# A change to a kernel

A Trainium2 kernel in raw Bass. Each change is traced through the code before it is run; then its result is given, and at the end why.

## The inputs

From the reference program:

~~~python
kernel_name = 'mk_flamingo_gated_d1_seqx_r4_0e168e'
~~~

The reference program's inputs, by name, type and shape:

~~~text
x: float32 [4, 1024, 256]
ctx_1024: float32 [4, 77, 256]
mask_BxS2_if1: int32 [4, 77]
g_xattn: float32 [1]
g_ffn: float32 [1]
L0_xattn_Wq: float32 [256, 256]
L0_xattn_Wk: float32 [256, 256]
L0_xattn_Wv: float32 [256, 256]
L0_xattn_Wo: float32 [256, 256]
L0_ffn_Wr: float32 [48, 256]
L0_ffn_W1: float32 [48, 4, 256, 256]
L0_ffn_b1: float32 [48, 4, 256]
L0_ffn_W2: float32 [48, 4, 256, 64]
L0_ffn_b2: float32 [48, 4, 64]
~~~

## The kernel

This version passes the check below. Parts that the changes do not touch are left out, as marked.

~~~python
from contextlib import ExitStack
import concourse.bass as bass
from concourse import mybir
F32 = mybir.dt.float32
BF16 = mybir.dt.bfloat16
I32 = mybir.dt.int32
U32 = mybir.dt.uint32
ALU = mybir.AluOpType
ACT = mybir.ActivationFunctionType
AX = mybir.AxisListType
one = bass.ds
P = 128
B, N, D = 4, 1024, 256
NK = 77
H, DK = 16, 16
DV = DK + 1
E, S, M, KO = 48, 4, 256, 64
KC = D // P
TOK = B * N
NT = TOK // P
CAP = int(1.5 * TOK / E)
EPS = 1e-5
HH = H // KC
FLAT = HH * NK
BANKS = ((0, 5), (5, 10), (10, 16))
CH = 124
NCH = -(-FLAT // CH)
# ... lines 28 to 35 stand in the diff
MASKED = -1e30
TAKEN = -3e38
GROUPS = ((0, 4), (4, 8), (8, 10))
PIECES = (((0, 5),), ((5, 8), (8, 10)), ((10, 16),))
# ... lines 40 to 47 stand in the diff
V_CTX = V_BIAS + B + KC
V_KEYS = V_CTX + HH
V_VALUES = V_KEYS + 2 * B
# ... lines 51 to 59 stand in the diff
    return a, n, a // NK, (a + n - 1) // NK - a // NK + 1
def there(k, lag):
    return not isinstance(k, int) or 0 <= k - lag < NT
def past(t, back):
    return not isinstance(t, int) or t >= back
def apart(eng, s, value):
# ... lines 66 to 71 stand in the diff
    out_rows = out.rearrange("b n d -> (b n) d")
    with ExitStack() as ctx:
        def sb(name, shape, dt=F32):
            return ctx.enter_context(nc.sbuf_tensor(name, shape, dt))
        score_ps = ctx.enter_context(nc.psum_tensor("score_ps", [P, 4, 512], F32))
        bank = [ctx.enter_context(nc.psum_tensor(f"bank{i}", [P, 512], F32)) for i in range(4)]
# ... lines 78 to 87 stand in the diff
        xg_in = [ctx.enter_context(nc.semaphore(f"xg_in{i}")) for i in range(4)]
        xall = sb("xall", [P, NT, D])
        wq, wk, wv, wo = (sb(n, [P, KC, D]) for n in ("wq", "wk", "wv", "wo"))
        kblk = sb("kblk", [P, B * KC, FLAT])
# ... lines 92 to 97 left out
        ident = sb("ident", [P, P])
        ident16 = sb("ident16", [P, P], BF16)
        head_of = sb("head_of", [P, HH])
        minus_half = sb("minus_half", [P, 1])
        gate_in = sb("gate_in", [P, 2])
        filler = sb("filler", [1, 4])
        gate = sb("gate", [P, 2])
        xn = sb("xn", [P, 2, D])
        xT = sb("xT", [P, 2, KC, P])
        qT = sb("qT", [P, 2, KC, P])
        prob = sb("prob", [P, 2, H * NK])
        probT = sb("probT", [P, 2, KC * NCH, P])
# ... lines 110 to 116 left out
        after = B * D + KC * B * NK
# ... lines 118 to 120 left out
        top = sb("top", [P, 2, H])
        den = sb("den", [P, 2, H])
        o_sb = sb("o_sb", [P, 2, D])
# ... lines 124 to 137 stand in the diff
        slot_of = sb("slot_of", [P, E], U32)
        pick = sb("pick", [P, W], U32)
        meta = sb("meta", [P, W, 2])
# ... lines 141 to 160 stand in the diff
        pv_psum, lg_psum = score_ps[:, 3, 0:H * DV], score_ps[:, 3, H * DV:H * DV + P]
        h_psum = [score_ps[:, 2 * v:2 * v + 2, :].rearrange("p a (m t) -> p (a m) t", t=P) for v in range(2)]
        def block_ps(q):
            c, i = divmod(q, NCH)
            _, n, _, nh = chunk(i)
# ... lines 166 to 172 left out
        def _(sp):
            def load_x(b, u):
                sp.dma_start(xpairs[:, 4 * b:4 * b + 4, u, :],
                             x[b, u * HALF:(u + 1) * HALF, :].rearrange("(j p) d -> p j d", p=P)
                             ).then_inc(x_in[2 * b + u], 16)
            def load_weights(e, i):
                sp.dma_start(w1[i][:], W1[one(e, 1)][0].rearrange("s (p c) m -> p s c m", c=KC)).then_inc(w_in[i], 16)
                sp.dma_start(w2[i][:], W2[one(e, 1)][0].rearrange("s (p c) k -> p s c k", c=2)).then_inc(w_in[i], 16)
                sp.dma_start(b2r[i][:], b2[one(e, 1)].rearrange("a s k -> a (s k)").broadcast_to([P, D])
                             ).then_inc(w_in[i], 16)
            def store_normed(b, j, u):
                sp.wait_ge(s["x2_ready"], 8 * b + 2 * j + u + 1)
                sp.dma_start(normed[one((8 * b + j + 4 * u) * P, P)], x2[:, u, :]).then_inc(x2_stored[u], 16)
            sp.dma_start(ctx_sb, ctx_in.rearrange("b k d -> k b d")).then_inc(s["ctx_in"], 16)
# ... lines 187 to 193 stand in the diff
            with sp.Fori(0, B) as b:
                with sp.Fori(0, 4) as j:
                    store_normed(b, j, 0)
                    store_normed(b, j, 1)
                for u in range(2):
                    sp.dma_start(out[one(b, 1)][0][u * HALF:(u + 1) * HALF].rearrange("(j p) d -> p j d", p=P),
                                 xpairs[:, one(4 * b, 4), u, :]).then_inc(s["out_stored"], 16)
# ... lines 201 to 205 left out
            sp.wait_ge(s["out_stored"], 16 * 2 * B)
        @block.gpsimd
        def _(pool):
            made = [0]
            def make(ins):
                made[0] += 1
                ins.then_inc(s["consts"], 1)
                pool.wait_ge(s["consts"], made[0])
            def affine(t, compare, fill, base, pattern, channel):
                make(pool.affine_select(out=t, in_=t, compare_op=compare, fill=fill, base=base, pattern=pattern,
                                        channel_multiplier=channel))
# ... lines 217 to 220 left out
            make(pool.memset(head_of[:], 1.0))
            affine(head_of[:], ALU.is_ge, 0.0, 0, [[-DK, HH]], 1)
# ... lines 223 to 229 stand in the diff
            for b in range(B):
# ... lines 231 to 273 stand in the diff
                pool.indirect_dma_start(meta[:, i, :], None, table,
                                        bass.IndirectOffsetOnAxis(ap=pick[:, i:i + 1], axis=0)
                                        ).then_inc(meta_in[i], 16)
            def gather_tokens(e, uses, i):
                pool.wait_ge(meta_in[i], apart(pool, s, 16 * uses + 16))
                if past(e, 4):
                    pool.wait_ge(s["xg_ps"], apart(pool, s, e - 3))
# ... lines 281 to 283 left out
            def scatter(e, i):
                pool.wait_ge(s["yo_ready"], apart(pool, s, e + 1))
                if past(e, 1):
                    pool.wait_ge(s["scattered"], apart(pool, s, 16 * e))
                pool.indirect_dma_start(out_rows, bass.IndirectOffsetOnAxis(ap=meta[:, i, 0:1].bitcast(U32), axis=0),
                                        yo[:, i % 2, :], None, compute_op=ALU.add).then_inc(s["scattered"], 16)
            def expert(it, i, last):
                e = W * it + i
                if not last or i + AHEAD < W:
                    gather_tokens(e + AHEAD, it + (i + AHEAD) // W, (i + AHEAD) % W)
                scatter(e, i)
# ... lines 295 to 308 stand in the diff
                for i in range(W):
# ... lines 310 to 312 left out
            pool.wait_ge(s["scattered"], 16 * E)
        @block.vector
        def _(dve):
            prep = [0]
            def link(ins):
                prep[0] += 1
                ins.then_inc(s["v_prep"], 1)
# ... lines 320 to 331 left out
            dve.wait_ge(s["consts"], C_HEADS)
# ... lines 333 to 344 left out
            for q in range(KC * NCH):
                _, n, _, nh = chunk(q % NCH)
                link(dve.tensor_copy(vblk[0:n, :, q, 0:nh * DV], block_ps(q)))
            dve.wait_ge(s["p_prep"], 5)
            link(dve.tensor_copy(wrT[:], bank[2][:, 0:KC * E].rearrange("p (c e) -> p c e", c=KC)))
            link(dve.tensor_copy(b1T[:].rearrange("p n c -> p c n"),
# ... lines 351 to 375 stand in the diff
                    dve.tensor_tensor(p[:, 0:H - 1, :].rearrange("p (q h) k -> p q h k", q=3), sc,
                                      top[:, v, 0:H - 1].rearrange("p (q h a) -> p q h a", q=3, a=1)
# ... lines 378 to 534 stand in the diff
                dve.wait_ge(s["xg_ps"], e + 1)
                dve.tensor_copy(xgT[:, v, :, :], bank[2][:, D * v:D * v + D].rearrange("p (c t) -> p c t", c=KC)
# ... lines 537 to 559 left out
        def _(act):
            for dst, src in ((mask_row, mask.rearrange("(a b) k -> a b k", a=1).broadcast_to([P, B, NK])),
# ... lines 562 to 566 left out
                act.dma_start(dst, src, allow_slow_non_contiguous=True).then_inc(s["small_in"], 16)
            act.preload_act_table(ACT.Exp)
            act.wait_ge(s["small_in"], 16 * 6)
            act.activation(gate[:], gate_in[:], ACT.Tanh).then_inc(s["a_prep"], 1)
            act.wait_ge(s["p_prep"], 2)
            act.wait_ge(s["consts"], C_HEADS)
            keys = kblk[:].rearrange("p (b c) (h k) -> p b c h k", c=KC, h=HH)
# ... lines 574 to 579 stand in the diff
                    act.activation(dst[:, v, :, :], src.rearrange("p (c t) -> p c t", c=KC), ACT.Copy, scale=scale
                                   ).then_inc(s[done], 1)
                def probs_out(g):
                    t, v = k - DLAG, (u + DLAG) % 2
                    q0, q1 = GROUPS[g]
# ... lines 585 to 590 stand in the diff
                    probs_out(0)
                    probs_out(1)
                if there(k, TLAG):
                    turn_out(k - TLAG, (u + TLAG) % 2, "q_ps", q_psum, qT, "q_sb", DK ** -0.5)
                if there(k, DLAG):
                    probs_out(2)
                if there(k, OLAG):
                    turn_out(k - OLAG, (u + OLAG) % 2, "oT_ps", ot_ps, oT, "oT_sb")
                if there(k, GLAG):
                    turn_out(k - GLAG, (u + GLAG) % 2, "x2T_ps", xt_ps, x2T, "x2T_sb")
                if there(k, SLAG):
# ... lines 602 to 612 stand in the diff
            for k in range(2 * FIRST_PAIR):
                step(k, k % 2)
            with act.Fori(FIRST_PAIR, LAST_PAIR) as n:
                for u in range(2):
# ... lines 617 to 630 stand in the diff
                for m in range(NM):
                    act.wait_ge(s["h_ps"], 2 * e + m // 4 + 1)
                    if m == 0 and past(e, 2):
                        act.wait_ge(s["y2_ps"], e - 1)
                    act.activation(hT[:, i % 2, m, :], h_psum[i % 2][:, m, :], ACT.Gelu,
                                   bias=b1T[:].rearrange("p n c -> p (n c)")[:, one(NM * e + m, 1)]
                                   ).then_inc(s["h_act"], 1)
            for i in range(W):
                expert(0, i)
# ... lines 640 to 646 stand in the diff
            pe.wait_ge(s["consts"], C_SHIFTED)
# ... lines 648 to 666 left out
            for q in range(KC * NCH):
                a, n, h0, nh = chunk(q % NCH)
                for h in range(nh):
                    at = CH - (NK * (h0 + h) - a)
# ... lines 671 to 682 left out
            pe.wait_ge(s["consts"], C_ALL)
            def turn(dst, src, v, done):
                for c in range(KC):
                    mm = pe.transpose(dst[:, c * P:(c + 1) * P], src[:, v, c * P:(c + 1) * P], ident[:])
                mm.then_inc(s[done], 1)
            def turn_probs(k, u, g):
# ... lines 689 to 696 left out
                for q in range(q0, q1):
                    a, n, _, _ = chunk(q % NCH)
# ... lines 699 to 701 left out
            def step(k, u):
                if there(k, SLAG):
# ... lines 704 to 708 left out
                    for q, pieces in enumerate(PIECES):
                        first, n = BANKS[q][0], (BANKS[q][1] - BANKS[q][0]) * NK
# ... lines 711 to 719 left out
                if there(k, TLAG):
                    t, v = k - TLAG, (u + TLAG) % 2
                    pe.wait_ge(s["xn_ready"], t + 1)
                    if there(k, GLAG + 1):
                        pe.wait_ge(s["x2T_sb"], k - GLAG)
# ... lines 725 to 744 left out
                if there(k, DLAG):
# ... lines 746 to 749 left out
                    if there(k, GLAG + 1):
                        pe.wait_ge(s["lg_sb"], k - GLAG)
                    for q in range(KC * NCH):
                        _, n, h0, nh = chunk(q % NCH)
# ... lines 754 to 758 left out
                if there(k, GLAG):
                    t, v = k - GLAG, (u + GLAG) % 2
                    pe.wait_ge(s["x2_ready"], t + 1)
# ... lines 762 to 770 left out
                if there(k, GLAG):
                    t, v = k - GLAG, (u + GLAG) % 2
                    pe.wait_ge(s["x2T_sb"], t + 1)
                    if past(t, 1):
                        pe.wait_ge(s["lg_sb"], t)
                    if there(k, DLAG):
                        pe.wait_ge(s["o_ready"], k - DLAG + 1)
# ... lines 778 to 783 left out
            with pe.Fori(FIRST_PAIR, LAST_PAIR) as n:
                for u in range(2):
                    step(2 * n + u, u)
# ... lines 787 to 793 stand in the diff
                    pe.wait_ge(s["xg_sb"], e - 1)
                for c in range(KC):
                    mm = pe.transpose(bank[2][:, D * (i % 2) + c * P:D * (i % 2) + (c + 1) * P], xg[i % 4][:, c::2],
# ... lines 797 to 855 left out
~~~

## The check

Each version is built for the chip and then run in the instruction-level simulator with its race detector on. The run must end, and the outputs must be finite and agree with the reference within bounds. A version can fail by a data race, a semaphore race, a deadlock, NaN or inf, wrong values, a read of memory that it has not written, or a refusal by the build. The simulator fills memory that was never written with NaN and refuses most reads of bytes that still belong to an earlier tile. The race detector takes semaphore waits and drains, with what follows from them, as order. Queue order serves between TensorE's matmuls and transposes, except in the row-tile case below; on another engine it does not order a compute instruction's write after an earlier compute instruction's read, whatever the distance. It also counts as data races, when nothing orders them, two engines on one PSUM bank and 32-partition quadrant, reads included; two matmuls from different row tiles of one tiling mode into one bank and quadrant; and two Pool instructions in which different Q7 cores both read or both write the same 16 partitions, the cores being counted from each operand's start partition. A wait on an engine's compute instruction covers its earlier compute instructions. Most reads of SBUF or PSUM bytes last written under another tensor's name are refused, padding included.

## Change 1, to the kernel above

~~~diff
--- before.py
+++ after.py
@@ -28,8 +28,15 @@
 HALF = N // 2
 G2 = 64
 LP = G2 + E
+LT = 4
+GT = LT // 2
+NG = NT // LT
+NL = 2 * NG
+GB = NG // B
+SORT = CAP.bit_length() - 1
 ROUNDS = CAP // 8
-NL = 2 * B
+RS = ROUNDS // LT
+STEPS = NG * LT
 W = 8
 LOOPS = E // W
 NM = S * 2
@@ -40,8 +47,7 @@
 WIDE = 5
 TLAG, SLAG, DLAG, OLAG, GLAG = 1, 2, 3, 4, 5
 FIRST_PAIR, LAST_PAIR = 4, NT // 2
-PICK = 14
-LAST_STEP = PICK + (B - 1) * 8
+PICK = GLAG + LT
 META = 6
 AHEAD = 3
 V_BIAS = 3
@@ -51,9 +57,10 @@
 V_BLOCKS = V_VALUES + KC * NCH
 V_PARAMS = V_BLOCKS + 2
 C_IDENT, C_SHIFTED, C_HEADS, C_ALL = 2, 4, 7, 14
+C_MERGE = C_ALL + 16
 A_GATE = 1
 A_KEYS = A_GATE + HH
-MERGE_MAX, MERGE_PLACE, MERGE_TABLE = 38, 70, 74
+MERGE_LIM, MERGE_PLACE, MERGE_SUM = 21, 49, 52
 def chunk(i):
     a = CH * i
     n = min(CH, FLAT - a)
@@ -66,6 +73,10 @@
     value = value if isinstance(value, int) else eng.to_reg(value)
     eng.wait_ge(s["ready"], 1)
     return value
+def sort_stage(dve, a, b, n, w):
+    av, bv = (t[:, 0:n * CAP].rearrange("p (m t w) -> p m t w", t=2, w=w) for t in (a, b))
+    return (dve.tensor_tensor(bv[:, :, 0, :], av[:, :, 0, :], av[:, :, 1, :], ALU.max),
+            dve.tensor_tensor(bv[:, :, 1, :], av[:, :, 0, :], av[:, :, 1, :], ALU.min))
 def build(nc, x, ctx_in, mask, g_xattn, g_ffn, Wq, Wk, Wv, Wo, Wr, W1, b1, W2, b2, out):
     normed = nc.dram_tensor("normed", [TOK, D], F32, kind="Internal").ap()
     table = nc.dram_tensor("table", [E * NL * CAP, 2], F32, kind="Internal").ap()
@@ -78,10 +89,10 @@
         names = """ready ctx_in wts_in small_in consts v_prep a_prep p_prep
             stat1 aggr1 var1 rstd1 xn_ready xT_ps xT_sb q_ps q_sb s_ps top_done s_sub p_exp pt_ps pt_sb pv_ps den_done
             o_ready oT_ps oT_sb y_ps x1_ready stat2 aggr2 var2 rstd2 x2_ready x2T_ps x2T_sb lg_ps lg_sb
-            work_ready eight places taken filed out_stored merge exp_done turn table_stored slots_ready
+            loaded eight places taken filed out_stored premerge ids_done merge exp_done turn table_stored slots_ready
             picked xg_ps xg_sb h_ps h_act y2_ps yb_done yo_ready scattered""".split()
         s = {n: ctx.enter_context(nc.semaphore(n)) for n in names}
-        x_in = [ctx.enter_context(nc.semaphore(f"x_in{i}")) for i in range(NL)]
+        x_in = [ctx.enter_context(nc.semaphore(f"x_in{i}")) for i in range(2 * B)]
         x2_stored = [ctx.enter_context(nc.semaphore(f"x2_stored{i}")) for i in range(2)]
         w_in = [ctx.enter_context(nc.semaphore(f"w_in{i}")) for i in range(W)]
         meta_in = [ctx.enter_context(nc.semaphore(f"meta_in{i}")) for i in range(W)]
@@ -124,14 +135,16 @@
         oT = sb("oT", [P, 2, KC, P])
         x2 = sb("x2", [P, 2, D])
         x2T = sb("x2T", [P, 2, KC, P])
-        ln1 = [sb(f"ln1_{n}", [P, 2, w]) for n, w in (("st", 6), ("mv", 2), ("var", 1), ("rstd", 1))]
-        ln2 = [sb(f"ln2_{n}", [P, 2, w]) for n, w in (("st", 6), ("mv", 2), ("var", 1), ("rstd", 1))]
-        logit = sb("logit", [LP, HALF])
-        work = sb("work", [LP, HALF])
-        m8 = sb("m8", [LP, 2, 8])
-        i8 = sb("i8", [LP, 2, 8], U32)
-        lval = sb("lval", [LP, B * ROUNDS, 8])
-        lidx = sb("lidx", [LP, B * ROUNDS, 8], U32)
+        ln1 = [sb(f"ln1_{n}", [P, 2, w]) for n, w in (("st", 6), ("mv", 2), ("var", 1), ("rstd", 2))]
+        ln2 = [sb(f"ln2_{n}", [P, 2, w]) for n, w in (("st", 6), ("mv", 2), ("var", 1), ("rstd", 2))]
+        logit = sb("logit", [LP, GB * GT * P])
+        work = sb("work", [LP, GT * P])
+        m8 = sb("m8", [LP, 2, RS, 8])
+        i8 = sb("i8", [LP, 2, RS, 8], U32)
+        lval = sb("lval", [LP, NG, CAP])
+        lidx = sb("lidx", [LP, NG, CAP], BF16)
+        logit_by_group = logit[:].rearrange("p (h c) -> p h c", h=GB)
+        lval_by_step, lidx_by_step = (a[:].rearrange("p g (s w) -> p (g s) w", s=LT) for a in (lval, lidx))
         w1 = [sb(f"w1_{i}", [P, S, KC, M]) for i in range(W)]
         w2 = [sb(f"w2_{i}", [P, S, 2, KO]) for i in range(W)]
         b2r = [sb(f"b2r_{i}", [P, D]) for i in range(W)]
@@ -141,20 +154,34 @@
         hT = probT[:, :, 0:NM, :]
         xg = [xn[:, 0, :], xn[:, 1, :]] + [qT[:, a].rearrange("p c t -> p (c t)") for a in range(2)]
         xgT, yb, yo = xT, o_sb, x2
-        listbase_i = sb("listbase_i", [E, NL], I32)
-        listbase = sb("listbase", [E, NL])
-        slot_i = lval[0:E].rearrange("p r w -> p (r w)")[:, 0:CAP].bitcast(I32)
-        slot_f = sb("slot_f", [E, CAP])
-        row_i = sb("row_i", [E, 1], I32)
-        row_f = sb("row_f", [E, 1])
-        small = sb("small", [E, 16, NL])
-        free = kblk[0:E].rearrange("p a f -> p (a f)")
-        vals8, ids, flags = (free[:, i * NL * CAP:(i + 1) * NL * CAP].rearrange("p (l c) -> p l c", l=NL)
-                             for i in range(3))
-        sort_a, sort_b = (free[:, 3 * NL * CAP + i * 4 * CAP:3 * NL * CAP + (i + 1) * 4 * CAP] for i in range(2))
-        expo = free[:, 4 * NL * CAP:4 * NL * CAP + CAP]
-        tab = prob[0:E].rearrange("p a f -> p (a f)")[:, 0:NL * CAP * 2].rearrange("p (l c w) -> p l c w", l=NL, w=2)
-        best_of, place_of = sort_a[:, 0:CAP], sort_b[:, 0:CAP]
+        listbase_i = sb("listbase_i", [LP, NG], I32)
+        listbase = sb("listbase", [LP, NG])
+        slot_i = lval[:, 0, :].bitcast(I32)
+        base_i = lval[:, 1, :].bitcast(I32)
+        slot_f = sb("slot_f", [LP, CAP])
+        base_f = sb("base_f", [LP, CAP])
+        both = sb("both", [LP, E])
+        lim = sb("lim", [LP, 2])
+        wz = sb("wz", [LP, 2])
+        counts = sb("counts", [LP, 2, NG])
+        cuts = sb("cuts", [LP, 2, NG])
+        cnt = sb("cnt", [E, 2, NL])
+        cut = sb("cut", [E, 2, NL])
+        run = sb("run", [E, 4, NG + NL])
+        small = sb("small", [E, 3, NL])
+        need, avail, eq = small[:, 0, 0:1], small[:, 1, :], small[:, 2, :]
+        free = kblk[0:LP].rearrange("p a f -> p (a f)")
+        at = [0]
+        def take(n):
+            at[0] += n
+            return free[:, at[0] - n:at[0]]
+        above, at_least, vexp = (take(NG * CAP).rearrange("p (l c) -> p l c", l=NG) for _ in range(3))
+        ahead_a, ahead_b = take(3 * CAP), take(3 * CAP)
+        sort_a, sort_b = take(CAP), take(CAP)
+        lower, expo, place = take(CAP)[0:E], take(CAP)[0:E], take(CAP)
+        best = sort_a[0:E]
+        ids_f = probT[0:LP].rearrange("p a q t -> p (a q t)")[:, 0:NG * CAP].rearrange("p (l c) -> p l c", l=NG)
+        tab = prob[0:LP].rearrange("p a f -> p (a f)")[:, 0:NG * CAP * 2].rearrange("p (l c w) -> p l c w", l=NG, w=2)
         xpairs = xall[:].rearrange("p (n u) d -> p n u d", u=2)
         xt_ps, q_psum = bank[2][:, 0:D], bank[2][:, D:2 * D]
         ot_ps, y_psum = bank[3][:, 0:D], bank[3][:, D:2 * D]
@@ -187,7 +214,7 @@
             load_x(0, 0)
             for dst, src in ((wk, Wk), (wv, Wv), (wq, Wq), (wo, Wo)):
                 sp.dma_start(dst[:], src.rearrange("(k p) n -> p k n", p=P)).then_inc(s["wts_in"], 16)
-            for i in range(1, NL):
+            for i in range(1, 2 * B):
                 load_x(i // 2, i % 2)
             for i in range(W):
                 load_weights(i, i)
@@ -223,7 +250,7 @@
             affine(head_of[:], ALU.is_ge, 0.0, DK - 1, [[DK, HH]], -1)
             make(pool.memset(minus_half[:], -0.5))
             make(pool.memset(logit[:], 0.0))
-            for i, (n, by) in enumerate((("filed", 4), ("taken", 1), ("work_ready", 1), ("ready", 1))):
+            for i, (n, by) in enumerate((("filed", 4), ("taken", 1), ("loaded", 2), ("ready", 1))):
                 pool.memset(filler[:, i:i + 1], 0.0).then_inc(s[n], by)
             make(pool.tensor_copy(ident16[:], ident[:]))
             pool.wait_ge(s["v_prep"], V_BIAS)
@@ -231,43 +258,58 @@
                 make(pool.affine_select(out=bias_tab[:, 2 * b, :], in_=row_bias[:, b, :], compare_op=ALU.is_ge,
                                         fill=MASKED, base=0, pattern=[[-1, NK]], channel_multiplier=1))
             assert made[0] == C_ALL
-            make(pool.iota(listbase_i[:], pattern=[[HALF, NL]], base=0, channel_multiplier=0))
+            make(pool.iota(listbase_i[:], pattern=[[N, B], [GT * P, GB]], base=0, channel_multiplier=0))
+            make(pool.iota(listbase_i[G2:LP], pattern=[[N, B], [GT * P, GB]], base=HALF, channel_multiplier=0))
             make(pool.iota(slot_i, pattern=[[1, CAP]], base=0, channel_multiplier=0))
-            make(pool.iota(row_i[:], pattern=[[0, 1]], base=0, channel_multiplier=NL * CAP))
+            make(pool.memset(base_f[:], 0.0))
+            make(pool.iota(base_i, pattern=[[1, CAP]], base=0, channel_multiplier=NL * CAP))
             make(pool.tensor_copy(listbase[:], listbase_i[:]))
             make(pool.tensor_copy(slot_f[:], slot_i))
-            make(pool.tensor_copy(row_f[:], row_i[:]))
+            make(pool.tensor_copy(base_f[0:E], base_i[0:E]))
+            for t in (both, lim, wz, counts, cuts, run):
+                make(pool.memset(t[:], 0.0))
+            make(pool.tensor_copy(both[0:E], ident[0:E, 0:E]))
+            make(pool.tensor_copy(both[G2:LP], ident[0:E, 0:E]))
+            assert made[0] == C_MERGE
             def rstd(t, u, ln, ready, mid, done):
                 _, mv, var, to = ln
                 pool.wait_ge(s[ready], apart(pool, s, t + 1))
                 pool.tensor_scalar(var[:, u, :], mv[:, u, 1:2], EPS, None, ALU.add).then_inc(s[mid], 1)
-                pool.wait_ge(s[mid], t + 1)
-                pool.tensor_tensor(to[:, u, :], var[:, u, :], minus_half[:], ALU.pow).then_inc(s[done], 1)
-            def file(r, rr):
-                pool.wait_ge(s["places"], r + 1)
-                pool.tensor_copy(lval[:, one(r, 1), :], m8[:, rr:rr + 1, :]).then_inc(s["filed"], 1)
-                pool.tensor_copy(lidx[:, one(r, 1), :], i8[:, rr:rr + 1, :]).then_inc(s["filed"], 1)
-            def step(k, u, picking):
+                pool.wait_ge(s[mid], 2 * t + 1)
+                pool.tensor_tensor(to[:, u, 0:1], var[:, u, :], minus_half[:], ALU.pow).then_inc(s[mid], 1)
+                pool.wait_ge(s[mid], apart(pool, s, 2 * t + 2))
+                pool.tensor_scalar(to[:, u, 1:2], mv[:, u, 0:1], to[:, u, 0:1], -1.0, ALU.mult, ALU.mult
+                                   ).then_inc(s[done], 1)
+            def file(q, v):
+                pool.wait_ge(s["places"], RS * q + RS)
+                pool.tensor_copy(lval_by_step[:, one(q, 1), :], m8[:, v:v + 1].rearrange("p a r w -> p a (r w)")
+                                 ).then_inc(s["filed"], 1)
+                pool.tensor_copy(lidx_by_step[:, one(q, 1), :], i8[:, v:v + 1].rearrange("p a r w -> p a (r w)")
+                                 ).then_inc(s["filed"], 1)
+            def step(k, u):
                 if there(k, 0):
                     rstd(k, u, ln1, "aggr1", "var1", "rstd1")
+                if past(k, PICK + 1):
+                    file(k - PICK - 1, (u + PICK + 1) % 2)
                 if there(k, OLAG):
                     rstd(k - OLAG, (u + OLAG) % 2, ln2, "aggr2", "var2", "rstd2")
-                if picking:
-                    for rr in range(2):
-                        file(2 * (k - PICK) + rr, rr)
-            for k in range(2 * FIRST_PAIR):
-                step(k, k % 2, False)
-            with pool.Fori(FIRST_PAIR, PICK // 2) as n:
+            for k in range(PICK + 1):
+                step(k, k % 2)
+            with pool.Fori((PICK + 1) // 2, LAST_PAIR) as n:
                 for u in range(2):
-                    step(2 * n + u, u, False)
-            with pool.Fori(PICK // 2, LAST_PAIR) as n:
-                for u in range(2):
-                    step(2 * n + u, u, True)
-            for k in range(NT, LAST_STEP):
-                step(k, k % 2, True)
-            with pool.Fori((B - 1) * ROUNDS // 2, B * ROUNDS // 2) as n:
-                for rr in range(2):
-                    file(2 * n + rr, rr)
+                    step(2 * n + u, u)
+            for k in range(NT, NT + GLAG):
+                step(k, k % 2)
+            q = NT + GLAG - PICK - 1
+            file(q, q % 2)
+            assert q + 1 == STEPS - LT
+            for q in range(STEPS - LT, STEPS):
+                file(q, q % 2)
+            pool.wait_ge(s["filed"], 2 * STEPS + 4)
+            pool.tensor_tensor(ids_f, lidx[:], listbase[:].rearrange("p (l a) -> p l a", a=1)
+                               .broadcast_to([LP, NG, CAP]), ALU.add).then_inc(s["ids_done"], 1)
+            pool.wait_ge(s["ids_done"], 1)
+            pool.tensor_copy(tab[:, :, :, 0].bitcast(U32), ids_f).then_inc(s["ids_done"], 1)
             def gather_meta(e, i):
                 pool.tensor_copy(pick[:, i:i + 1], slot_of[:, one(e, 1)]).then_inc(s["picked"], 1)
                 pool.wait_ge(s["picked"], apart(pool, s, e + 1))
@@ -295,14 +337,16 @@
                 if not last or i + META < W:
                     gather_meta(e + META, (i + META) % W)
             pool.wait_ge(s["slots_ready"], 1)
-            pool.wait_ge(s["table_stored"], 16)
+            pool.wait_ge(s["table_stored"], 32)
             for u in range(2):
                 pool.wait_ge(x2_stored[u], 16 * NT // 2)
             pool.wait_ge(s["out_stored"], 16 * 2 * B)
-            for e in range(META):
+            for e in range(AHEAD):
                 gather_meta(e, e)
             for e in range(AHEAD):
                 gather_tokens(e, 0, e)
+            for e in range(AHEAD, META):
+                gather_meta(e, e)
             for i in range(W):
                 expert(0, i, False)
             with pool.Fori(1, LOOPS - 1) as it:
@@ -351,25 +395,43 @@
                                  bank[3][:, 0:2 * E * S].rearrange("p (c n) -> p c n", c=2)))
             assert prep[0] == V_PARAMS
             dve.wait_ge(s["a_prep"], A_GATE)
-            def stats(t, u, ln, stat, aggr):
-                st, mv, _, _ = ln
-                dve.bn_stats(st[:, u, :], xall[:, one(t, 1), :]).then_inc(s[stat], 1)
-                dve.wait_ge(s[stat], apart(dve, s, t + 1))
-                dve.bn_aggr(mv[:, u, :], st[:, u, :]).then_inc(s[aggr], 1)
-            def normalise(t, u, ln, to, rstd, done):
-                dve.wait_ge(s[rstd], t + 1)
-                dve.tensor_scalar(to[:, u:u + 1, :], xall[:, one(t, 1), :], ln[1][:, u, 0:1], ln[3][:, u, :],
-                                  ALU.subtract, ALU.mult).then_inc(s[done], 1)
-            def step(k, u, picking):
+            def load_logits(g):
+                dve.wait_ge(s["lg_sb"], LT * g + LT)
+                dve.wait_ge(s["taken"], ROUNDS * g + 1)
+                dve.tensor_copy(work[:].rearrange("p (a c) -> p a c", a=1), logit_by_group[:, one(g % GB, 1), :]
+                                ).then_inc(s["loaded"], 1)
+            def most_of(q, v, rr, first=False):
+                if first:
+                    dve.wait_ge(s["loaded"], apart(dve, s, q // LT + 3))
+                else:
+                    dve.wait_ge(s["taken"], apart(dve, s, RS * q + rr + 1))
+                if rr == 0:
+                    dve.wait_ge(s["filed"], apart(dve, s, 2 * q + 2))
+                dve.max(m8[:, v, rr, :], work[:]).then_inc(s["eight"], 1)
+            def places_of(q, v, rr):
+                dve.wait_ge(s["eight"], apart(dve, s, RS * q + rr + 1))
+                dve.max_index(i8[:, v, rr, :], m8[:, v, rr, :], work[:]).then_inc(s["places"], 1)
+            def take_out(q, v, rr):
+                dve.wait_ge(s["places"], apart(dve, s, RS * q + rr + 1))
+                dve.match_replace(work[:], m8[:, v, rr, :], work[:], TAKEN).then_inc(s["taken"], 1)
+            def step(k, u):
+                q, vq = k - PICK, (u + PICK) % 2
+                picking = past(k, PICK)
+                first = picking and (u - PICK) % LT == 0
+                t, v = k - SLAG, (u + SLAG) % 2
                 if there(k, SLAG):
-                    t, v = k - SLAG, (u + SLAG) % 2
                     sc = score_ps[:, 0:3, 0:WIDE * NK].rearrange("p q (h k) -> p q h k", h=WIDE)
                     last = score_ps[:, 2:3, WIDE * NK:(WIDE + 1) * NK]
                     p = prob[:, v, :].rearrange("p (h k) -> p h k", k=NK)
                     dve.wait_ge(s["s_ps"], t + 1)
+                    dve.tensor_reduce(top[:, v, H - 1:H], last, AX.X, ALU.max).then_inc(s["top_done"], 1)
                     dve.tensor_reduce(top[:, v, 0:H - 1].rearrange("p (q h) -> p q h", q=3), sc, AX.X, ALU.max
                                       ).then_inc(s["top_done"], 1)
-                    dve.tensor_reduce(top[:, v, H - 1:H], last, AX.X, ALU.max).then_inc(s["top_done"], 1)
+                if first:
+                    load_logits(q // LT)
+                if picking:
+                    most_of(q, vq, 0, first)
+                if there(k, SLAG):
                     dve.wait_ge(s["top_done"], 2 * t + 2)
                     if past(t, 2):
                         dve.wait_ge(s["pt_ps"], 3 * (t - 1))
@@ -378,157 +440,160 @@
                                       .broadcast_to([P, 3, WIDE, NK]), ALU.subtract).then_inc(s["s_sub"], 1)
                     dve.tensor_tensor(p[:, H - 1:H, :], last, top[:, v:v + 1, H - 1:H].broadcast_to([P, 1, NK]),
                                       ALU.subtract).then_inc(s["s_sub"], 1)
+                if picking:
+                    places_of(q, vq, 0)
                 if there(k, 0):
                     if isinstance(k, int) and k < 2:
                         dve.wait_ge(x_in[k], 16)
-                    stats(k, u, ln1, "stat1", "aggr1")
+                    dve.bn_stats(ln1[0][:, u % 2, :], xall[:, one(k, 1), :]).then_inc(s["stat1"], 1)
+                if picking:
+                    take_out(q, vq, 0)
+                if there(k, 0):
+                    dve.wait_ge(s["stat1"], apart(dve, s, k + 1))
+                    dve.bn_aggr(ln1[1][:, u % 2, :], ln1[0][:, u % 2, :]).then_inc(s["aggr1"], 1)
+                if picking:
+                    for rr in (1, 2):
+                        most_of(q, vq, rr)
+                        places_of(q, vq, rr)
+                        take_out(q, vq, rr)
+                    most_of(q, vq, 3)
+                t, v = k - DLAG, (u + DLAG) % 2
                 if there(k, DLAG):
-                    t, v = k - DLAG, (u + DLAG) % 2
                     pv = pv_psum.rearrange("p (h d) -> p h d", d=DV)
                     inverse = den[:, v, :].rearrange("p (h a) -> p h a", a=1)
                     dve.wait_ge(s["pv_ps"], t + 1)
                     dve.reciprocal(inverse, pv[:, :, DK:DV]).then_inc(s["den_done"], 1)
+                if picking:
+                    places_of(q, vq, 3)
+                if there(k, DLAG):
                     dve.wait_ge(s["den_done"], t + 1)
                     if past(t, 2):
                         dve.wait_ge(s["oT_ps"], t - 1)
                     dve.tensor_tensor(o_sb[:, v, :].rearrange("p (h d) -> p h d", d=DK), pv[:, :, 0:DK],
                                       inverse.broadcast_to([P, H, DK]), ALU.mult).then_inc(s["o_ready"], 1)
+                t, v = k - OLAG, (u + OLAG) % 2
                 if there(k, OLAG):
-                    t, v = k - OLAG, (u + OLAG) % 2
                     dve.wait_ge(s["y_ps"], t + 1)
                     dve.scalar_tensor_tensor(out=xall[:, one(t, 1), :], in0=y_psum.rearrange("p (a d) -> p a d", a=1),
                                              scalar=gate[:, 0:1], in1=xall[:, one(t, 1), :], op0=ALU.mult,
                                              op1=ALU.add).then_inc(s["x1_ready"], 1)
+                if picking:
+                    take_out(q, vq, 3)
+                if there(k, OLAG):
                     dve.wait_ge(s["x1_ready"], apart(dve, s, t + 1))
-                    stats(t, v, ln2, "stat2", "aggr2")
-                if there(k, 0):
-                    if past(k, 2):
-                        dve.wait_ge(s["xT_ps"], k - 1)
-                    normalise(k, u, ln1, xn, "rstd1", "xn_ready")
-                if there(k, OLAG):
-                    t, v = k - OLAG, (u + OLAG) % 2
-                    if past(t, 2):
-                        dve.wait_ge(s["x2T_ps"], t - 1)
-                        dve.wait_ge(x2_stored[v], 8 * (t - v))
-                    normalise(t, v, ln2, x2, "rstd2", "x2_ready")
-                if picking:
-                    for rr in range(2):
-                        pick_eight(2 * (k - PICK) + rr, rr)
-            def take_logits(b):
-                dve.wait_ge(s["lg_sb"], 8 * b + 8)
-                if past(b, 1):
-                    dve.wait_ge(s["taken"], ROUNDS * b + 1)
-                dve.tensor_copy(work[:], logit[:]).then_inc(s["work_ready"], 1)
-                dve.wait_ge(s["work_ready"], apart(dve, s, b + 2))
-            def pick_eight(r, rr):
-                if past(r, 1):
-                    dve.wait_ge(s["taken"], apart(dve, s, r + 1))
-                dve.wait_ge(s["filed"], apart(dve, s, 2 * r + 2))
-                dve.max(m8[:, rr, :], work[:]).then_inc(s["eight"], 1)
-                dve.wait_ge(s["eight"], apart(dve, s, r + 1))
-                dve.max_index(i8[:, rr, :], m8[:, rr, :], work[:]).then_inc(s["places"], 1)
-                dve.wait_ge(s["places"], apart(dve, s, r + 1))
-                dve.match_replace(work[:], m8[:, rr, :], work[:], TAKEN).then_inc(s["taken"], 1)
-            for k in range(2 * FIRST_PAIR):
-                step(k, k % 2, False)
-            for i in range(2, NL):
-                dve.wait_ge(x_in[i], 16)
-            with dve.Fori(FIRST_PAIR, PICK // 2) as n:
-                for u in range(2):
-                    step(2 * n + u, u, False)
-            with dve.Fori(0, 2) as b:
-                take_logits(b)
-                with dve.Fori(0, 4) as j:
-                    for u in range(2):
-                        step(8 * b + 2 * j + PICK + u, u, True)
-            take_logits(2)
-            for k in range(PICK + 16, LAST_STEP):
-                step(k, k % 2, True)
-            take_logits(3)
-            with dve.Fori((B - 1) * ROUNDS // 2, B * ROUNDS // 2) as n:
-                for rr in range(2):
-                    pick_eight(2 * n + rr, rr)
+                    dve.bn_stats(ln2[0][:, v, :], xall[:, one(t, 1), :]).then_inc(s["stat2"], 1)
+                    dve.wait_ge(s["stat2"], apart(dve, s, t + 1))
+                    dve.bn_aggr(ln2[1][:, v, :], ln2[0][:, v, :]).then_inc(s["aggr2"], 1)
+            for k in range(3 * LT):
+                if k == 2:
+                    for i in range(2, 2 * B):
+                        dve.wait_ge(x_in[i], 16)
+                step(k, k % LT)
+            with dve.Fori(3, NT // LT) as n:
+                for u in range(LT):
+                    step(LT * n + u, u)
+            for k in range(NT, NT + GLAG):
+                step(k, k % LT)
+            ordered = [0]
+            def order_some(i):
+                level, stage = divmod(i, SORT + 1)
+                if i:
+                    dve.wait_ge(s["premerge"], ordered[0])
+                a, b = (ahead_a, ahead_b) if stage % 2 else (ahead_b, ahead_a)
+                n = (3, 2, 1)[level]
+                if stage:
+                    ins = sort_stage(dve, a, b, n, CAP >> stage)
+                elif level == 0:
+                    ins = (dve.tensor_tensor(b[:].rearrange("p (n c) -> p n c", n=n), lval[:, 0:6:2, :],
+                                             lval[:, 1:6:2, ::-1], ALU.max),)
+                else:
+                    ins = (dve.tensor_tensor(b[:, 0:CAP], a[:, 0:CAP], a[:, CAP:2 * CAP][:, ::-1], ALU.max),)
+                    if level == 1:
+                        ins += (dve.tensor_tensor(b[:, CAP:2 * CAP], a[:, 2 * CAP:3 * CAP], lval[:, 6, ::-1],
+                                                  ALU.max),)
+                for one_of in ins:
+                    one_of.then_inc(s["premerge"], 1)
+                ordered[0] += len(ins)
+            dve.wait_ge(s["filed"], 2 * (STEPS - LT) + 4)
+            for r in range(ROUNDS):
+                q, rr = STEPS - LT + r // RS, r % RS
+                if r == 0:
+                    load_logits(NG - 1)
+                most_of(q, q % 2, rr, r == 0)
+                if 2 * r < 3 * (SORT + 1):
+                    order_some(2 * r)
+                places_of(q, q % 2, rr)
+                if 2 * r < 3 * (SORT + 1):
+                    order_some(2 * r + 1)
+                take_out(q, q % 2, rr)
             merged = [0]
-            def then(ins):
+            def then(ins, more=False):
                 merged[0] += 1
                 ins.then_inc(s["merge"], 1)
-                dve.wait_ge(s["merge"], merged[0])
-            dve.wait_ge(s["filed"], 2 * B * ROUNDS + 4)
-            dve.wait_ge(s["consts"], C_ALL + 6)
-            listed = vals8[:]
-            for g in range(2):
-                lv = lval[G2 * g:G2 * g + E].rearrange("p (b r) w -> p b (r w)", b=B)
-                li = lidx[G2 * g:G2 * g + E].rearrange("p (b r) w -> p b (r w)", b=B)
-                then(dve.tensor_copy(listed[:, g::2, :], lv))
-                then(dve.tensor_copy(ids[:, g::2, :], li))
-            A_, B_ = sort_a[:], sort_b[:]
-            def sort(n):
-                a, b = A_, B_
-                w = CAP // 2
-                while w:
-                    av = a[:, 0:n * CAP].rearrange("p (m t w) -> p m t w", t=2, w=w)
-                    bv = b[:, 0:n * CAP].rearrange("p (m t w) -> p m t w", t=2, w=w)
-                    dve.tensor_tensor(bv[:, :, 0, :], av[:, :, 0, :], av[:, :, 1, :], ALU.max).then_inc(s["merge"], 1)
-                    merged[0] += 1
-                    then(dve.tensor_tensor(bv[:, :, 1, :], av[:, :, 0, :], av[:, :, 1, :], ALU.min))
+                if not more:
+                    dve.wait_ge(s["merge"], merged[0])
+            dve.wait_ge(s["premerge"], ordered[0])
+            dve.wait_ge(s["filed"], 2 * STEPS + 4)
+            dve.wait_ge(s["consts"], C_MERGE)
+            then(dve.tensor_tensor(sort_a, ahead_b[:, 0:CAP], lval[:, NG - 1, ::-1], ALU.max))
+            for stage in range(SORT):
+                larger, smaller = sort_stage(dve, *((sort_b, sort_a) if stage % 2 else (sort_a, sort_b)), 1,
+                                             CAP >> stage + 1)
+                then(larger, True)
+                then(smaller)
+            then(dve.tensor_copy(lower, sort_b[G2:LP]))
+            then(dve.tensor_tensor(best, sort_b[0:E], lower[:, ::-1], ALU.max))
+            then(dve.tensor_reduce(lim[0:E, 0:1], best, AX.X, ALU.min), True)
+            then(dve.tensor_reduce(lim[0:E, 1:2], best, AX.X, ALU.max))
+            then(dve.tensor_scalar(lim[0:E, 1:2], lim[0:E, 1:2], -1.0, None, ALU.mult))
+            then(dve.tensor_copy(lim[G2:LP], lim[0:E]))
+            assert merged[0] == MERGE_LIM, merged[0]
+            then(dve.tensor_scalar(above, lval[:], lim[:, 0:1], None, ALU.is_gt), True)
+            then(dve.tensor_scalar(at_least, lval[:], lim[:, 0:1], None, ALU.is_ge))
+            then(dve.tensor_reduce(counts[:, 0, :], above, AX.X, ALU.add), True)
+            then(dve.tensor_reduce(counts[:, 1, :], at_least, AX.X, ALU.add))
+            def by_list(t, half):
+                return t[:].rearrange("p k (b u h) -> p k b u h", b=B, u=2)[:, :, :, half, :]
+            def of_half(t, half):
+                return t[G2 * half:G2 * half + E].rearrange("p k (b h) -> p k b h", b=B)
+            for half in range(2):
+                then(dve.tensor_copy(by_list(cnt, half), of_half(counts, half)), half == 0)
+            gt, ge = cnt[:, 0, :], cnt[:, 1, :]
+            def sums(a, b, to):
+                w = 1
+                while w < NL:
+                    if 2 * w == NL:
+                        dst = to
+                    else:
+                        dst = run[:, b, NG:]
+                    then(dve.tensor_tensor(dst, run[:, a, NG:], run[:, a, NG - w:NG + NL - w], ALU.add))
                     a, b = b, a
-                    w //= 2
-                return a, b
-            def halve(to, lists):
-                n = lists.shape[1] // 2
-                then(dve.tensor_tensor(to[:, 0:n * CAP].rearrange("p (n c) -> p n c", n=n), lists[:, 0::2, :],
-                                       lists[:, 1::2, ::-1], ALU.max))
-            halve(A_, listed)
-            a, b = sort(4)
-            halve(b, a[:, 0:4 * CAP].rearrange("p (n c) -> p n c", n=4))
-            A_, B_ = b, a
-            a, b = sort(2)
-            halve(b, a[:, 0:2 * CAP].rearrange("p (n c) -> p n c", n=2))
-            best, place = best_of, place_of
-            least, most, nmost, need, zsum, wz = (small[:, 12 + i // NL, i % NL:i % NL + 1] for i in range(6))
-            gt, ge, eq, before, avail, take, upto, rest = (small[:, i, :] for i in range(8))
-            then(dve.tensor_reduce(least, best, AX.X, ALU.min))
-            then(dve.tensor_reduce(most, listed[:, :, 0], AX.X, ALU.max))
-            then(dve.tensor_scalar(nmost, most, -1.0, None, ALU.mult))
-            assert merged[0] == MERGE_MAX or print("MERGE_MAX", merged[0]) is None
-            for to, op in ((gt, ALU.is_gt), (ge, ALU.is_ge)):
-                then(dve.tensor_scalar(flags[:], listed, least, None, op))
-                then(dve.tensor_reduce(to, flags[:], AX.X, ALU.add))
-            then(dve.tensor_tensor(eq, ge, gt, ALU.subtract))
+                    w *= 2
+            then(dve.tensor_tensor(run[:, 0, NG + 1:], ge[:, 0:NL - 1], gt[:, 0:NL - 1], ALU.subtract), True)
+            then(dve.tensor_tensor(eq, ge, gt, ALU.subtract), True)
             then(dve.tensor_reduce(need, gt, AX.X, ALU.add))
-            then(dve.tensor_scalar(need, need, -1.0, float(CAP), ALU.mult, ALU.add))
-            def prefix(to, of, inclusive):
-                if inclusive:
-                    then(dve.tensor_copy(to[:, 0:1], of[:, 0:1]))
-                else:
-                    then(dve.memset(to[:, 0:1], 0.0))
-                for i in range(1, NL):
-                    then(dve.tensor_tensor(to[:, i:i + 1], to[:, i - 1:i], of[:, i - 1 + inclusive:i + inclusive],
-                                           ALU.add))
-            prefix(before, eq, 0)
-            then(dve.tensor_scalar(avail, before, -1.0, need, ALU.mult, ALU.add))
-            then(dve.tensor_scalar(avail, avail, 0.0, None, ALU.max))
-            then(dve.tensor_tensor(take, avail, eq, ALU.min))
-            then(dve.tensor_tensor(take, take, gt, ALU.add))
-            prefix(upto, take, 1)
-            then(dve.tensor_scalar(rest, take, -1.0, float(CAP), ALU.mult, ALU.add))
-            fl = flags[:, 0:NL - 1, :]
-            then(dve.tensor_tensor(fl, slot_f[:].rearrange("p (a c) -> p a c", a=1).broadcast_to([E, NL - 1, CAP]),
-                                   upto[:, 0:NL - 1].rearrange("p (l a) -> p l a", a=1).broadcast_to([E, NL - 1, CAP]),
-                                   ALU.is_ge))
-            then(dve.tensor_tensor(fl, fl, rest[:, 0:NL - 1].rearrange("p (l a) -> p l a", a=1)
-                                   .broadcast_to([E, NL - 1, CAP]), ALU.mult))
-            then(dve.tensor_reduce(place, fl.rearrange("p l c -> p c l"), AX.X, ALU.add))
-            then(dve.scalar_tensor_tensor(out=place, in0=place, scalar=row_f[:, 0:1], in1=slot_f[:], op0=ALU.add,
-                                          op1=ALU.add))
-            assert merged[0] == MERGE_PLACE or print("MERGE_PLACE", merged[0]) is None
-            then(dve.tensor_tensor(tab[:, :, :, 0].bitcast(U32), ids[:],
-                                   listbase[:].rearrange("p (l a) -> p l a", a=1).broadcast_to([E, NL, CAP]), ALU.add))
-            dve.wait_ge(s["exp_done"], 2)
-            then(dve.reciprocal(wz, zsum))
-            then(dve.tensor_tensor(wz, wz, gate[0:E, 1:2], ALU.mult))
-            then(dve.tensor_scalar(tab[:, :, :, 1], listed, wz, None, ALU.mult))
-            assert merged[0] == MERGE_TABLE or print("MERGE_TABLE", merged[0]) is None
+            then(dve.tensor_scalar(need, need, -1.0, float(CAP), ALU.mult, ALU.add), True)
+            sums(0, 1, avail)
+            then(dve.tensor_scalar(avail, avail, -1.0, need, ALU.mult, ALU.add))
+            then(dve.scalar_tensor_tensor(out=avail, in0=avail, scalar=0.0, in1=eq, op0=ALU.max, op1=ALU.min))
+            then(dve.tensor_tensor(run[:, 2, NG:], avail, gt, ALU.add))
+            then(dve.tensor_scalar(cut[:, 1, :], run[:, 2, NG:], -1.0, float(CAP), ALU.mult, ALU.add), True)
+            sums(2, 3, cut[:, 0, :])
+            for half in range(2):
+                then(dve.tensor_copy(of_half(cuts, half), by_list(cut, half)), half == 0)
+            upto, rest = (cuts[:, i, :].rearrange("p (l a) -> p l a", a=1).broadcast_to([LP, NG, CAP])
+                          for i in range(2))
+            then(dve.tensor_tensor(above, slot_f[:].rearrange("p (a c) -> p a c", a=1).broadcast_to([LP, NG, CAP]),
+                                   upto, ALU.is_ge))
+            then(dve.tensor_tensor(above, above, rest, ALU.mult))
+            then(dve.tensor_reduce(place, above.rearrange("p l c -> p c l"), AX.X, ALU.add))
+            then(dve.tensor_tensor(place, place, base_f[:], ALU.add))
+            assert merged[0] == MERGE_PLACE, merged[0]
+            dve.wait_ge(s["exp_done"], 1)
+            then(dve.reciprocal(wz[0:E, 0:1], wz[0:E, 1:2]))
+            then(dve.tensor_tensor(wz[0:E, 0:1], wz[0:E, 0:1], gate[0:E, 1:2], ALU.mult))
+            then(dve.tensor_copy(wz[G2:LP, 0:1], wz[0:E, 0:1]))
+            assert merged[0] == MERGE_SUM, merged[0]
             dve.wait_ge(s["turn"], 1)
             dve.tensor_copy(slot_of[:], bank[0][:, 0:E]).then_inc(s["slots_ready"], 1)
             def turned(e, v):
@@ -574,6 +639,10 @@
             for h in range(HH):
                 act.activation(keys[:, :, 1, h, :], score_ps[:, 3, 0:B * NK].rearrange("p (b k) -> p b k", b=B),
                                ACT.Copy, scale=head_of[:, h:h + 1]).then_inc(s["a_prep"], 1)
+            def normalise(t, u, ln, to, rstd, done):
+                act.wait_ge(s[rstd], t + 1)
+                act.activation(to[:, u:u + 1, :], xall[:, one(t, 1), :], ACT.Identity, bias=ln[3][:, u, 1:2],
+                               scale=ln[3][:, u, 0:1]).then_inc(s[done], 1)
             def step(k, u):
                 def turn_out(t, v, ready, src, dst, done, scale=1.0):
                     act.wait_ge(s[ready], t + 1)
@@ -585,6 +654,12 @@
                     act.wait_ge(s["pt_ps"], 3 * t + g + 1)
                     act.activation(probT[0:CH, v, q0:q1, :], bank[g % 2][0:CH, 0:P * (q1 - q0)]
                                    .rearrange("p (q t) -> p q t", t=P), ACT.Copy).then_inc(s["pt_sb"], 1)
+                if there(k, GLAG):
+                    t, v = k - GLAG, (u + GLAG) % 2
+                    if past(t, 2):
+                        act.wait_ge(s["x2T_ps"], t - 1)
+                        act.wait_ge(x2_stored[v], 8 * (t - v))
+                    normalise(t, v, ln2, x2, "rstd2", "x2_ready")
                 if there(k, TLAG):
                     turn_out(k - TLAG, (u + TLAG) % 2, "xT_ps", xt_ps, xT, "xT_sb")
                 if there(k, DLAG):
@@ -602,11 +677,15 @@
                     t, v = k - SLAG, (u + SLAG) % 2
                     act.wait_ge(s["s_sub"], 2 * t + 2)
                     act.activation(prob[:, v, :], prob[:, v, :], ACT.Exp).then_inc(s["p_exp"], 1)
+                if there(k, 0):
+                    if past(k, 2):
+                        act.wait_ge(s["xT_ps"], k - 1)
+                    normalise(k, u, ln1, xn, "rstd1", "xn_ready")
                 if there(k, GLAG):
                     t, v = k - GLAG, (u + GLAG) % 2
                     act.wait_ge(s["lg_ps"], t + 1)
                     if past(t, 8):
-                        act.wait_ge(s["work_ready"], t // 8 + 1)
+                        act.wait_ge(s["loaded"], t // LT + 1)
                     j = t // 2 % 4
                     act.activation(logit[G2 * v:G2 * v + E, one(j * P, P)], lg_psum[G2 * v:G2 * v + E, :], ACT.Copy
                                    ).then_inc(s["lg_sb"], 1)
@@ -617,14 +696,18 @@
                     step(2 * n + u, u)
             for k in range(NT, NT + GLAG):
                 step(k, k % 2)
-            act.wait_ge(s["merge"], MERGE_MAX)
-            nmost, zsum = small[:, 12, 2:3], small[:, 12, 4:5]
-            act.activation(expo[:], best_of, ACT.Exp, bias=nmost, accum_out=zsum).then_inc(s["exp_done"], 1)
-            act.wait_ge(s["merge"], MERGE_PLACE)
-            act.activation(vals8[:], vals8[:], ACT.Exp, bias=nmost).then_inc(s["exp_done"], 1)
-            act.wait_ge(s["merge"], MERGE_TABLE)
-            act.dma_start(table.rearrange("(e c) w -> e c w", e=E), tab[:].rearrange("p l c w -> p (l c) w")
-                          ).then_inc(s["table_stored"], 16)
+            act.wait_ge(s["merge"], MERGE_LIM)
+            act.activation(expo, best, ACT.Exp, bias=lim[0:E, 1:2], accum_out=wz[0:E, 1:2]).then_inc(s["exp_done"], 1)
+            act.activation(vexp, lval[:], ACT.Exp, bias=lim[:, 1:2]).then_inc(s["exp_done"], 1)
+            act.wait_ge(s["exp_done"], 2)
+            act.wait_ge(s["merge"], MERGE_SUM)
+            act.activation(tab[:, :, :, 1], vexp, ACT.Copy, scale=wz[:, 0:1]).then_inc(s["exp_done"], 1)
+            act.wait_ge(s["ids_done"], 2)
+            act.wait_ge(s["exp_done"], 3)
+            rows = table.rearrange("(e b u c) w -> u e b (c w)", e=E, b=B, u=2)
+            for half in range(2):
+                act.dma_start(rows[half], tab[G2 * half:G2 * half + E].rearrange("p (b h) c w -> p b (h c w)", b=B)
+                              ).then_inc(s["table_stored"], 16)
             act.preload_act_table(ACT.Gelu)
             def expert(it, i):
                 e = W * it + i
@@ -640,7 +723,7 @@
             with act.Fori(1, LOOPS) as it:
                 for i in range(W):
                     expert(it, i)
-            act.wait_ge(s["table_stored"], 16)
+            act.wait_ge(s["table_stored"], 32)
         @block.tensor
         def _(pe):
             pe.wait_ge(s["ctx_in"], 16)
@@ -787,7 +870,7 @@
             for k in range(NT, NT + GLAG):
                 step(k, k % 2)
             pe.wait_ge(s["merge"], MERGE_PLACE)
-            pe.transpose(bank[0][:, 0:E], place_of, ident[0:E, 0:E]).then_inc(s["turn"], 1)
+            pe.matmul(bank[0][:, 0:E], place, both[:], start=True, stop=True).then_inc(s["turn"], 1)
             def turn_tokens(e, uses, i):
                 pe.wait_ge(xg_in[i % 4], 16 * uses + 16)
                 if past(e, 2):
~~~

### Trace

1. The diff, in order.
- Constants: CAP=128, LT=4, GT=2, NG=8, NL=16, GB=2, SORT=7, ROUNDS=16, RS=4, STEPS=32, PICK=9. New merge counts 21/49/52, and C_MERGE=C_ALL+16.
- New `sort_stage`. Semaphores `loaded`, `premerge`, `ids_done`.
- Buffers: `work` is halved to 256 columns, `lval` is [112,8,128], `lidx` is BF16, rstd has two columns, and scratch is carved from `kblk`, `probT`, `prob`.
- Pool: new constants, a three-instruction `rstd`, `file` per step, ids into `tab`.
- Vector: picking is interleaved into steps; the merge runs on two partition halves.
- Scalar: `normalise` moves here, and it writes the weights and two table DMAs. PE: a matmul replaces the transpose.

2. Picking counts. `loaded` starts at 2, and load g takes it to g+3, which is what `q // LT + 3` asks. Scalar, before overwriting group G=t//4, waits `t // LT + 1` = G+1, met by load G-2, whose columns share g%2. `taken` starts at 1; load g waits 16g+1, so all 16 earlier replacements are done. `filed` starts at 4 and rises by 2 per step; buffer q%2 needs file q-2, that is 2q+2, as coded. `file` waits 4q+4 places.

3. Trips. On Vector, k=9 is q=0, u=1, `first` true; in the loop k=4n+u with u=1 gives q=4n-8. The tail k=32..36 gives q=23..27, with load 6 at k=33. The last loop does 28..31 with load 7 (`loaded`=10). Pool files 0..21 in its loop, 22..26 in the tail, then 27, and `q + 1 == STEPS - LT` holds (28). Parity agrees, as LT is even.

4. Does load g wait on something later? At k=4g+9 it needs `lg_sb` 4g+4, made by Scalar in step k-1. That step waits on Vector work of step k-1 or earlier. File q-2 is Pool step k-1. No cycle appears.

5. Vector no longer waits `rstd1`/`rstd2`. Can `bn_aggr` for tile k+2 overwrite `mv` while Pool's new third instruction reads it? At step k+2 Vector first passes `dve.wait_ge(s["s_ps"], t + 1)` for tile k. Those scores come through qT and xT from `xn_ready`, which Scalar raises after `rstd1`, which Pool's third instruction raises. That chain orders `mv`, `st` and, through `aggr1`, `var` and the rstd columns.
For ln2 at tile t (step t+4): PE passed `pe.wait_ge(s["x2_ready"], t + 1)` for tile t-2 in step t+3, before any PE output of step t+4. Vector waits `y_ps` just before, so it holds in tail step 35 too.

6. Pool `rstd`: mid rises twice per tile, waits 2t+1 and 2t+2 match. The result is -mean·rstd, and Identity with scale rstd and that bias equals the old subtraction and product. The Trainium skill gives activation as func(scale·in+bias) with [128,1] pointers, so the operands are legal. The write to `xn` waits `xT_ps` k-1, and `x2` waits `x2T_ps` and `x2_stored` 8(t-v); these waits moved with the code. Scalar's `xall` read follows Vector's `x_in` waits through `aggr1`.

7. Scalar order: normalise of x2 tile k-5 stands at the head of step k and needs Vector step k-1 and Pool step k-1. Normalise of xn tile k comes after `s_sub` of k-2, which Vector issues before `bn_stats(k)`. Nothing blocks in a ring.

8. Pool constants after C_ALL: eight instructions, six memsets, two copies, total 16. `both[G2:LP]` shifts partitions, and the second iota starts at 64. Different Q7 cores touch those partitions, but `make` waits after each instruction. Scratch in `lval[:,0]` and `[:,1]` is read before `file` runs.

9. Indices: 0..255 fit BF16 exactly. `listbase` gives 1024b+256h, plus 512 on the upper half, matching tile 8b+2j+u. List number (b,u,h) is in token order.

10. Scratch sizes: 3·1024+2·384+2·128+3·128=4480 of 4928 `kblk` columns. `ids_f` takes 1024 of 2560, and `tab` 2048 of 2464. Could PE still read these? Vector writes `ahead_a` only after `load_logits(7)` waits `lg_sb` 32, which covers all PE attention work. Pool's ids follow `places` of steps 28..31, which follow the same wait.

11. Pre-merge: stage 0 writes `ahead_a`, odd stages go a to b, and stage 7 ends in `ahead_b`. Level 1 reads three lists plus list 6; `filed` ≥ 60 covers lists 0..6. Twenty-four stages fit in r=0..11, two per round. Each waits all earlier `premerge` increments, so ping-pong overwrites are ordered. Pool's later files go to list 7, a different range.

12. Merge count: 1+14+1+1+2+1+1=21. Then 2, 2, 2 gives 27; three gives 30; need 31; sums 35; avail 37; take 38; rest 39; sums 43; copies 45; four gives 49. Three more give 52. All asserts hold. In `sums`, w=8 reads from column 0, in zero padding written by the memset; the fourth pass writes `to`. `need` unwaited at 31 is read after the sums' waits.

13. Place: including the last list adds nothing, since its upto is 128 and slot<128. Rows 48..63 have `cuts` 0, `base_f` 0 and `both` 0, so they are finite and contribute nothing. The matmul with `both` adds the two halves, values below 98304, exact in fp32. M=128, N=48, K=112 in one bank, with `start=True`. The order comes from `merge` 49.

14. Weights: `wz` rows 48..63 are zeroed; `exp_done` 1 gates the reciprocal and `merge` 52 gates the Copy. Is Pool's `tab[...,0]` write beside Scalar's `tab[...,1]` a conflict? They are alternate 4-byte words, so no byte is shared. Both DMAs wait `ids_done` 2 and `exp_done` 3, and readers wait 32. Rows (e b u c) with c=256 match `l*128+pos`. The Gelu write to `probT` follows the `ids_done` wait.

15. Space: `lval` +2048, `base_f` +512, `both` +192, `run` +384, less `work` 1024 and smaller items: about 2.5 KiB more per partition. Some allocations are left out, so no total can be formed.

16. No fault was found. The riskiest new access is the reuse of `mv` and the rstd slots without Vector's own rstd wait, closed by `dve.wait_ge(s["s_ps"], t + 1)` and, for ln2, by PE's `x2_ready` wait before `y_ps`. The remaining doubt is the unseen space total and hidden users of the aliased buffers. A pass is forecast.

Verdict before the run: it passes the check (chance of passing: 80 in 100).

### Result

The version passed the check.

## Why change 1 passed

A near version read memory that it had not written, or went out of bounds:

~~~text
RuntimeError: Attempt to read data for sbuf tensor wz (id: 82) accessed memory that's partially uninitialized
~~~

From that version to this one (the hunks that bear on the fault; 9 others are left out):

~~~diff
--- before.py
+++ after.py
@@ -58,5 +58,5 @@
 V_PARAMS = V_BLOCKS + 2
 C_IDENT, C_SHIFTED, C_HEADS, C_ALL = 2, 4, 7, 14
-C_MERGE = C_ALL + 15
+C_MERGE = C_ALL + 16
 A_GATE = 1
 A_KEYS = A_GATE + HH
@@ -265,5 +267,5 @@
             make(pool.tensor_copy(slot_f[:], slot_i))
             make(pool.tensor_copy(base_f[0:E], base_i[0:E]))
-            for t in (both, lim, counts, cuts, run):
+            for t in (both, lim, wz, counts, cuts, run):
                 make(pool.memset(t[:], 0.0))
             make(pool.tensor_copy(both[0:E], ident[0:E, 0:E]))
~~~

The place that could most easily have broken is `wz`, declared `[LP, 2]` with LP = G2+E = 112 rows. The merge fills `wz[0:E, 0:1]` (rows 0 to 47) and copies it to `wz[G2:LP, 0:1]` (rows 64 to 111). Nothing there touches rows 48 to 63. Scalar then runs `act.activation(tab[:, :, :, 1], vexp, ACT.Copy, scale=wz[:, 0:1])` over all 112 rows.

In the passing version `for t in (both, lim, wz, counts, cuts, run)` writes zero there. Its memset is the eleventh of the sixteen `make` calls after C_ALL, which `C_MERGE = C_ALL + 16` counts. Vector waits C_MERGE before its first instruction that raises `merge`, and Scalar's first touch of `wz` waits MERGE_LIM, so the memset precedes both engines.

The near version had `(both, lim, counts, cuts, run)` and `C_ALL + 15`. Its message names `wz` as "partially uninitialized"; the message does not name the reader, but the full-height Copy is likely, as the other printed reads stop at `0:E`. The deciding rule, no read of bytes never written, comes from the message and the stated check. Rows 48 to 63 of `tab` are never stored: the DMAs take 0 to 47 and 64 to 111. On a chip the missing memset would probably leave the outputs unchanged (not run).

The trace in hindsight. The forecast was right. Step 14 decided it: "`wz` rows 48..63 are zeroed", with step 8's count of 16 tying the memset to C_MERGE. Recounted: 8+6+2 = 16 constants; merge totals 21, 49 and 52; scratch 4480 of 4928; growth 2584 bytes, which agrees with "about 2.5 KiB". Steps 5 and 10 rest partly on left-out PE lines, among them those that raise `s_ps` and `y_ps`. The pass settles, for the simulator, the doubts in steps 15 and 16 about the space total and hidden users of the aliased buffers. Step 16 ranked the `mv` reuse as riskiest; the near version's failure lay in `wz`.

To carry over. When a change packs two partition groups with a gap into one tile and an instruction spans the full height, check that every operand, per-partition scale included, is written in the gap rows, and that the added initialiser is counted in the semaphore constant.
